# A change to a kernel

A Trainium2 kernel in Tile. Each change is traced through the code before it is run; then its result is given, and at the end why.

## The reference

~~~python
import numpy as np
import jax
import jax.numpy as jnp
def _softmax(x, axis=-1):
    return jax.nn.softmax(x, axis=axis)
def _gelu(x):
    return jax.nn.gelu(x, approximate=True)
def _silu(x):
    return jax.nn.silu(x)
def _sigmoid(x):
    return jax.nn.sigmoid(x)
def _layernorm(x, axis=-1, eps=1e-5):
    m = jnp.mean(x, axis=axis, keepdims=True)
    v = jnp.var(x, axis=axis, keepdims=True)
    return (x - m) / jnp.sqrt(v + eps)
def _scatter_add(tgt, idx, src, axis=0):
    return tgt.at[idx].add(src)
def _segment_sum(src, seg, n):
    return jax.ops.segment_sum(src, seg, n)
kernel_name = 'mk_conv_preact_d2_conv_nhwc768_6fa7ff'
def setup_inputs(seed: int = 0):
    np.random.seed(seed)
    _w = jnp.asarray
    def _rec_inputs():
        import jax
        import jax.numpy as jnp
        _gk = jax.random.key(seed)
        x = -0.0005963 + 1.001 * jax.random.normal(jax.random.fold_in(_gk, 1), (4, 32, 32, 768), jnp.float32)
        return x
    x = _rec_inputs()
    def _L0_conv_setup():
        import jax, jax.numpy as jnp
        import numpy as np
        NUM_HEADS = 12
        def _get_rel_pos(size: int, rel_pos: jnp.ndarray) -> jnp.ndarray:
            coords = jnp.arange(size)[:, None] - jnp.arange(size)[None, :] + (size - 1)
            return rel_pos[coords]
        key = jax.random.key(seed)
        ks = jax.random.split(key, 6)
        C = 768
        hd = C // NUM_HEADS
        H = W = 32
        x = jax.random.normal(ks[0], (4, H, W, C), dtype=jnp.float32)
        Wqkv = jax.random.normal(ks[1], (C, 3 * C), dtype=jnp.float32) * 0.02
        Wproj = jax.random.normal(ks[2], (C, C), dtype=jnp.float32) * 0.02
        bproj = jax.random.normal(ks[3], (C,), dtype=jnp.float32) * 0.02
        rel_pos_h = jax.random.normal(ks[4], (2 * H - 1, hd), dtype=jnp.float32) * 0.02
        rel_pos_w = jax.random.normal(ks[5], (2 * W - 1, hd), dtype=jnp.float32) * 0.02
        return {'x': x, 'Wqkv': Wqkv, 'Wproj': Wproj, 'bproj': bproj, 'rel_pos_h': rel_pos_h, 'rel_pos_w': rel_pos_w}
    _L0_conv_all = _L0_conv_setup()
    _L0_conv_in = {k: v for k, v in _L0_conv_all.items() if k in ('Wqkv', 'Wproj', 'bproj', 'rel_pos_h', 'rel_pos_w', )}
    del _L0_conv_all
    def _L1_conv_setup():
        import jax, jax.numpy as jnp
        import numpy as np
        NUM_HEADS = 12
        def _rel_index(size):
            return jnp.arange(size)[:, None] - jnp.arange(size)[None, :] + (size - 1)
        key = jax.random.key(seed)
        ks = jax.random.split(key, 7)
        B, H, W, C = (192, 14, 14, 768)
        d = C // NUM_HEADS
        L = 2 * 14 - 1
        return {'x': jax.random.normal(ks[0], (B, H, W, C), dtype=jnp.float32), 'qkv_w': jax.random.normal(ks[1], (3 * C, C), dtype=jnp.float32) * 0.02, 'qkv_b': jax.random.normal(ks[2], (3 * C,), dtype=jnp.float32) * 0.02, 'proj_w': jax.random.normal(ks[3], (C, C), dtype=jnp.float32) * 0.02, 'proj_b': jax.random.normal(ks[4], (C,), dtype=jnp.float32) * 0.02, 'rel_pos_h': jax.random.normal(ks[5], (L, d), dtype=jnp.float32) * 0.02, 'rel_pos_w': jax.random.normal(ks[6], (L, d), dtype=jnp.float32) * 0.02}
    _L1_conv_all = _L1_conv_setup()
    _L1_conv_in = {k: v for k, v in _L1_conv_all.items() if k in ('qkv_w', 'qkv_b', 'proj_w', 'proj_b', 'rel_pos_h', 'rel_pos_w', )}
    del _L1_conv_all
    return {
        "x": x,
        "L0_conv_Wqkv": _L0_conv_in["Wqkv"],
        "L0_conv_Wproj": _L0_conv_in["Wproj"],
        "L0_conv_bproj": _L0_conv_in["bproj"],
        "L0_conv_rel_pos_h": _L0_conv_in["rel_pos_h"],
        "L0_conv_rel_pos_w": _L0_conv_in["rel_pos_w"],
        "L1_conv_qkv_w": _L1_conv_in["qkv_w"],
        "L1_conv_qkv_b": _L1_conv_in["qkv_b"],
        "L1_conv_proj_w": _L1_conv_in["proj_w"],
        "L1_conv_proj_b": _L1_conv_in["proj_b"],
        "L1_conv_rel_pos_h": _L1_conv_in["rel_pos_h"],
        "L1_conv_rel_pos_w": _L1_conv_in["rel_pos_w"],
    }
def reference(x, L0_conv_Wqkv, L0_conv_Wproj, L0_conv_bproj, L0_conv_rel_pos_h, L0_conv_rel_pos_w, L1_conv_qkv_w, L1_conv_qkv_b, L1_conv_proj_w, L1_conv_proj_b, L1_conv_rel_pos_h, L1_conv_rel_pos_w):
    import jax
    import jax.numpy as jnp
    def _L0_conv_ref(x, Wqkv, Wproj, bproj, rel_pos_h, rel_pos_w):
        import jax, jax.numpy as jnp
        import numpy as np
        NUM_HEADS = 12
        def _get_rel_pos(size: int, rel_pos: jnp.ndarray) -> jnp.ndarray:
            coords = jnp.arange(size)[:, None] - jnp.arange(size)[None, :] + (size - 1)
            return rel_pos[coords]
        B, H, W, C = x.shape
        hn = NUM_HEADS
        hd = C // hn
        scale = hd ** (-0.5)
        S = H * W
        qkv = x @ Wqkv
        qkv = qkv.reshape(B, S, 3, hn, hd)
        qkv = jnp.transpose(qkv, (2, 0, 3, 1, 4)).reshape(3, B * hn, S, hd)
        q, k, v = (qkv[0], qkv[1], qkv[2])
        Rh = _get_rel_pos(H, rel_pos_h)
        Rw = _get_rel_pos(W, rel_pos_w)
        r_q = q.reshape(B * hn, H, W, hd)
        rel_h = jnp.einsum('bhwc,hkc->bhwk', r_q, Rh)
        rel_w = jnp.einsum('bhwc,wkc->bhwk', r_q, Rw)
        bias = rel_h[..., :, None] + rel_w[..., None, :]
        bias = bias.reshape(B * hn, S, S)
        scores = scale * jnp.einsum('bqc,bkc->bqk', q, k) + bias
        attn = jax.nn.softmax(scores, axis=-1)
        out = jnp.einsum('bqk,bkc->bqc', attn, v)
        out = out.reshape(B, hn, H, W, hd)
        out = jnp.transpose(out, (0, 2, 3, 1, 4)).reshape(B, H, W, C)
        return out @ Wproj + bproj
    def _L1_conv_ref(x, qkv_w, qkv_b, proj_w, proj_b, rel_pos_h, rel_pos_w):
        import jax, jax.numpy as jnp
        import numpy as np
        NUM_HEADS = 12
        def _rel_index(size):
            return jnp.arange(size)[:, None] - jnp.arange(size)[None, :] + (size - 1)
        B, H, W, C = x.shape
        d = rel_pos_h.shape[1]
        nh = C // d
        N = H * W
        scale = jnp.asarray(d, jnp.float32) ** (-0.5)
        qkv = x.reshape(B, N, C) @ qkv_w.T + qkv_b
        qkv = qkv.reshape(B, N, 3, nh, d).transpose(2, 0, 3, 1, 4).reshape(3, B * nh, N, d)
        q, k, v = (qkv[0], qkv[1], qkv[2])
        q = q * scale
        attn = jnp.einsum('bnd,bmd->bnm', q * scale, k)
        Rh = rel_pos_h[_rel_index(H)]
        Rw = rel_pos_w[_rel_index(W)]
        r_q = q.reshape(B * nh, H, W, d)
        rel_h = jnp.einsum('bhwc,hkc->bhwk', r_q, Rh)
        rel_w = jnp.einsum('bhwc,wkc->bhwk', r_q, Rw)
        attn = (attn.reshape(B * nh, H, W, H, W) + rel_h[:, :, :, :, None] + rel_w[:, :, :, None, :]).reshape(B * nh, N, N)
        attn = jax.nn.softmax(attn, axis=-1)
        out = jnp.einsum('bnm,bmd->bnd', attn, v)
        out = out.reshape(B, nh, H, W, d).transpose(0, 2, 3, 1, 4).reshape(B, H, W, C)
        out = out @ proj_w.T + proj_b
        return out
    def _gn(v, G=32, eps=1e-5):
        B_, H_, W_, C_ = v.shape
        g = v.reshape(B_, H_, W_, G, C_ // G)
        m = jnp.mean(g, axis=(1, 2, 4), keepdims=True)
        s = jnp.var(g, axis=(1, 2, 4), keepdims=True)
        return ((g - m) / jnp.sqrt(s + eps)).reshape(v.shape)
    def _ln_c(v, eps=1e-6):
        m = jnp.mean(v, axis=-1, keepdims=True)
        s = jnp.var(v, axis=-1, keepdims=True)
        return (v - m) / jnp.sqrt(s + eps)
    def _ln_t(v, eps=1e-5):
        m = jnp.mean(v, axis=-1, keepdims=True)
        s = jnp.var(v, axis=-1, keepdims=True)
        return (v - m) / jnp.sqrt(s + eps)
    def _to_tokens(v):
        B_, H_, W_, C_ = v.shape
        return v.reshape(B_, H_ * W_, C_)
    def _from_tokens(t, like):
        return t.reshape(like.shape)
    x = x + _L0_conv_ref(_gn(x), L0_conv_Wqkv, L0_conv_Wproj, L0_conv_bproj, L0_conv_rel_pos_h, L0_conv_rel_pos_w)
    x = x + _L1_conv_ref(_gn(x), L1_conv_qkv_w, L1_conv_qkv_b, L1_conv_proj_w, L1_conv_proj_b, L1_conv_rel_pos_h, L1_conv_rel_pos_w)
    return x
~~~

## The kernel

This version passes the check below. Parts that the changes do not touch are left out, as marked.

~~~python
from contextlib import ExitStack
import concourse.bass as bass
import concourse.tile as tile
from concourse import mybir
from concourse._compat import with_exitstack
FP = mybir.dt.float32
AF = mybir.ActivationFunctionType
ALU = mybir.AluOpType
ENGINES = {getattr(mybir.EngineType, e) for e in ("PE", "DVE", "Activation", "Pool", "SP")}
P = 128
B, HW, C = 4, 32, 768
S = HW * HW
NH, D = 12, 64
NC = C // P
NT = S // P
NG, GS = 32, C // 32
EPS = 1e-5
SCALE = D ** -0.5
HALF = 512
LAYERS = 2
NP = NH // 2
FULL = 2 * HW - 1
BIG = 3.0e38
NB = NC // 2
WIDE = HW + 4
ROWS = (slice(0, D), slice(D, P))
UNITS = 35
@with_exitstack
def attention_blocks(ctx: ExitStack, tc: tile.TileContext, a: dict, out: bass.AP):
    nc = tc.nc
    PSUM = bass.MemoryType.PSUM
    const = ctx.enter_context(tc.tile_pool(name="const", bufs=1))
    wpool = ctx.enter_context(tc.tile_pool(name="weights", bufs=1))
    wopool = ctx.enter_context(tc.tile_pool(name="wo", bufs=4))
    upool = ctx.enter_context(tc.tile_pool(name="unit", bufs=UNITS))
    qkpool = ctx.enter_context(tc.tile_pool(name="qk", bufs=2))
    vpool = ctx.enter_context(tc.tile_pool(name="v", bufs=3))
    scpool = ctx.enter_context(tc.tile_pool(name="sc", bufs=6))
    tmppool = ctx.enter_context(tc.tile_pool(name="tmp", bufs=1))
    tbpool = ctx.enter_context(tc.tile_pool(name="tb", bufs=2))
    ptpool = ctx.enter_context(tc.tile_pool(name="pt", bufs=2))
    relpool = ctx.enter_context(tc.tile_pool(name="rel", bufs=3))
    spool = ctx.enter_context(tc.tile_pool(name="sums", bufs=NC // 2))
    small = ctx.enter_context(tc.tile_pool(name="small", bufs=4))
    dram = ctx.enter_context(tc.tile_pool(name="scratch", bufs=1, space=bass.MemoryType.DRAM))
    dram4 = ctx.enter_context(tc.tile_pool(name="scratch4", bufs=5, space=bass.MemoryType.DRAM))
    dram2 = ctx.enter_context(tc.tile_pool(name="scratch2", bufs=2, space=bass.MemoryType.DRAM))
    ps_s = ctx.enter_context(tc.tile_pool(name="ps_s", bufs=2, space=PSUM))
    ps_m = ctx.enter_context(tc.tile_pool(name="ps_m", bufs=2, space=PSUM))
    mid = [dram.tile([C, S], FP, tag=f"mid{b}", name=f"mid{b}") for b in range(B)]
# ... lines 51 to 53 left out
    NI = len(images)
    NPAIR = NI * NP
    def unit(name):
        return upool.tile([P, HALF], FP, tag="u", name=name)
    xn_of = {im: [[None] * NC, [None] * NC] for im in range(NI)}
    w_of, wv_of, wo_of = {}, {}, {}
    def chunk(rows, c):
        return rows.rearrange("(p c) s -> p c s", c=NC)[:, c, :]
    def load_x(im, c, h):
        l, b = images[im]
        xn_of[im][h][c] = unit(f"xn_{im}_{c}_{h}")
        load_half(xn_of[im][h][c], l, b, c, h)
    def load_half(to, l, b, c, h):
        nc.sync.dma_start(out=to, in_=chunk(srcs[l][b], c)[:, h * HALF : (h + 1) * HALF])
    def weights_of(g, name):
        if (g, name) not in w_of:
            n = NC if name in "ac" else NB
            w_of[g, name] = wpool.tile([P, n, P], FP, tag=f"w{name}", name=f"w{name}_{g}")
        return w_of[g, name]
    def load_w(g, name):
        im, pair = divmod(g, NP)
        src = a[f"wqk{images[im][0]}"][pair, "ac".index(name)]
        nc.sync.dma_start(out=weights_of(g, name), in_=src.rearrange("p (c o) -> p c o", c=NC))
    def load_wv(g):
        im, pair = divmod(g, NP)
        w = wpool.tile([P, NC, 2 * P], FP, tag="wv", name=f"wv_{g}")
        wv_of[g] = w, None
        nc.sync.dma_start(
            out=w, in_=a[f"wv{images[im][0]}"][pair // 2].rearrange("p (c o) -> p c o", c=NC)
        )
    def combine(g, stage):
        wa, wc, t1, t2, t4 = (weights_of(g, name) for name in "ac124")
        sub = lambda to, x, y: nc.gpsimd.tensor_tensor(to, x, y, ALU.subtract)
        if stage == 0:
            sub(t1, wc[:, :NB], wa[:, :NB])
            sub(wc[:, :NB], wc[:, NB:], wc[:, :NB])
        else:
            sub(t2, wc[:, NB:], t1)
            sub(t4, wa[:, NB:], t2)
    def combine_values(g, stage):
# ... lines 94 to 100 left out
        else:
            t2 = wpool.tile([P, NB, P], FP, tag="w2", name=f"wv2_{g}")
# ... lines 103 to 105 left out
    same_group = ptpool.tile([P, 2, 4, NT, 2, HW], FP, tag="pt", name="same_group")
# ... lines 107 to 114 left out
    for l in range(LAYERS):
        tab = const.tile([P, 2, 2 * HW], FP, tag=f"tab{l}", name=f"tab{l}")
# ... lines 117 to 135 left out
    for l in range(LAYERS):
        t = const.tile([P, NC], FP, tag=f"bo{l}", name=f"bo{l}")
        nc.sync.dma_start(out=t, in_=a[f"bo{l}"])
        bo.append(t)
    bqkv = const.tile([P, 3, NP], FP, tag="bqkv", name="bqkv")
    nc.sync.dma_start(out=bqkv, in_=a["bqkv1"].rearrange("p (k n) -> p k n", k=3))
    means = const.tile([P, NI, 2], FP, tag="means", name="means")
    half_stats = {}
    def stats(im, c, i, x):
        if im not in half_stats:
            half_stats[im] = small.tile([P, 2 * NC, 6], FP, tag="st", bufs=2, name=f"st_{im}"), set()
        st, done = half_stats[im]
        nc.vector.bn_stats(st[:, 2 * c + i, :], x)
        done.add((c, i))
        if len(done) == 2 * NC:
            nc.vector.bn_aggr(means[:, im, :], st.rearrange("p n s -> p (n s)"))
    def norm_first():
# ... lines 153 to 156 left out
        work = small.tile([P, NC + 2], FP, tag="nrm", bufs=2, name="nrm_0")
        off, part, inv, shift, root, mid = (work[:, k : k + 1] for k in range(6))
        total = ps_m.tile([P, 2, HALF], FP, tag="m", name="groups_0")[:, :, 0]
        spare = ps_m.tile([P, 2, HALF], FP, tag="m", name="spare_0")
        def busy(x):
            nc.tensor.matmul(spare[:, 0, : x.shape[-1]], lhsT=same_group, rhs=x, start=True, stop=True)
# ... lines 163 to 167 left out
        for _ in range(2):
            busy(same_group)
        nc.tensor.matmul(total[:, 1:2], lhsT=same_group, rhs=part, start=True, stop=True)
        for _ in range(4):
# ... lines 172 to 177 left out
        def apply(c, h, scalar):
            x = xn_of[0][h][c]
            if scalar:
                nc.scalar.activation(x, x, AF.Identity, bias=shift, scale=inv)
            else:
                nc.vector.tensor_scalar(x, x, inv, shift, ALU.mult, ALU.add)
        def exponential_table():
            nc.scalar.activation(root, shift, AF.Exp, scale=0.0)
        return apply, exponential_table
    turned = [const.tile([P, HW], FP, tag=f"turned{k}", name=f"turned{k}") for k in range(3)]
    for t in turned:
        nc.gpsimd.memset(t, 0.0)
    def norm(im):
        work = small.tile([P, NC + 2], FP, tag="nrm", bufs=2, name=f"nrm_{im}")
# ... lines 192 to 194 left out
        by_group = lambda x: x.rearrange("p (g k) -> p g k", k=n)
        def spread(to, x):
            total = work[:, : HW // n]
            nc.vector.tensor_reduce(total, by_group(x), mybir.AxisListType.X, ALU.add)
            nc.vector.tensor_scalar(
                by_group(to), total.unsqueeze(2).to_broadcast([P, HW // n, n]), 1.0 / n, None, ALU.mult
            )
        def group_means():
            nc.vector.tensor_copy(w0[:, :2], means[:, im, :])
            nc.vector.transpose(w1, w0)
            spread(w0, w1)
        def squares():
            nc.gpsimd.tensor_tensor(w1, w1, w0, ALU.subtract)
            nc.gpsimd.tensor_tensor(w1, w1, w1, ALU.mult)
        def group_variances():
            spread(w1, w1)
            nc.vector.transpose(w2, w0)
            nc.vector.transpose(w0, w1)
            nc.vector.tensor_scalar(var, w2[:, 1:2], w0[:, 0:1], EPS, ALU.add, ALU.add)
            nc.scalar.activation(inv, var, AF.Sqrt)
        def inverses():
            nc.vector.reciprocal(inv, inv)
            nc.vector.tensor_scalar(shift, w2[:, 0:1], inv, -1.0, ALU.mult, ALU.mult)
        def apply(c, h):
            x = xn_of[im][h][c]
            nc.scalar.activation(x, x, AF.Identity, bias=shift, scale=inv)
        return {6: group_means, 7: group_variances, 0: inverses}, squares, apply
    sum_tiles = {}
    def sums(im, which, c, engine=nc.gpsimd):
        x0, x1 = xn_of[im]
        if which != 1:
            sum_tiles[im, which, c] = spool.tile(
                [P, HALF], FP, tag=f"s{which}", name=f"s{which}_{im}_{c}"
            )
        s = lambda k: sum_tiles[im, k, c]
        to, x, y = {
            1: lambda: (x1[c], x1[c], x1[c + NB]),
            2: lambda: (s(2), x1[c], x0[c]),
            3: lambda: (s(3), x0[c], x1[c]),
            4: lambda: (s(4), x0[c + NB], s(2)),
        }[which]()
        engine.tensor_tensor(to, x, y, ALU.add if which == 1 else ALU.subtract)
    qk_of, v_of, rel_of, t_of = {}, {}, {}, {}
    class Crossed:
        def __init__(self, make):
            self.make, self.parts = make, None
        def part(self):
            self.parts = self.parts or self.make()
            self.last = next(self.parts, None)
        def between(self, scalar=False):
            x = self.last[:, 0:1]
            if scalar:
                nc.scalar.copy(x, x)
                return
            nc.vector.tensor_reduce(x, x, mybir.AxisListType.X, ALU.max)
    def crossed(t, pairs, two, kept=1):
        n = len(pairs)
        for half in range(2):
            for at in range(n):
                at = n - 1 - at if half else at
                for h in range(2):
                    h = h ^ half
                    to, w, x = two(t, pairs[at], h, ROWS[h ^ half])
                    nc.tensor.matmul(
                        to, lhsT=w, rhs=x, start=at == half == 0, stop=at == 0 and half == 1
                    )
            if half == 0:
                yield two(t, pairs[n - 1], 1, slice(0, P))[kept]
    def products(g, kind):
        im, pair = divmod(g, NP)
        wa, wc, t1, t2, t4 = (weights_of(g, name) for name in "ac124")
        x0, x1 = xn_of[im]
        s2, s3, s4 = ([sum_tiles.get((im, k, c)) for c in range(NB)] for k in (2, 3, 4))
        bias = images[im][0] > 0
        if kind == 0:
            for which, tag in enumerate("qk"):
                qk_of[g, which] = qkpool.tile([P, S], FP, tag=tag, name=f"{tag}_{g}")
        q, k = qk_of[g, 0], qk_of[g, 1]
        t = ps_m.tile([P, 2, HALF], FP, tag="m", name=f"pj_{g}_{kind}")
# ... lines 274 to 279 left out
        if kind == 3:
            w, x = ops[0]
            for c in range(NB):
                for h, rows in enumerate(ROWS):
                    nc.tensor.matmul(
                        t[:, h, :], lhsT=w[rows, c, :], rhs=x[c][rows, :],
# ... lines 286 to 295 left out
        kept = qs[1].rearrange("p (a m) -> p a m", a=4)
        def add(to, x, y, which=None):
            if which is None or not bias:
                nc.vector.tensor_tensor(to, x, y, ALU.add)
            else:
                nc.vector.scalar_tensor_tensor(
                    to, x, bqkv[:, which, pair : pair + 1], y, ALU.add, ALU.add
                )
        ts = [turned(x) for x in ts]
        if kind == 0:
            nc.scalar.copy(kept, ts[0])
            add(turned(qs[0]), ts[1], kept, 0)
            early_positions.append(lambda: positions(g, 0))
        elif kind == 1:
            add(ks[0], ts[0], kept)
# ... lines 311 to 315 left out
        else:
            add(ks[0], ts[0], ks[0], 1)
            add(ks[0], ts[1], ks[0])
            if g + 1 < NPAIR:
                later.append(lambda: load_w(g + 1, "c"))
    def values(g, kind):
        im = g // NP
        w, w2 = wv_of[g]
        x0, x1 = xn_of[im]
        s2, s3, s4 = ([sum_tiles.get((im, k, c)) for c in range(NB)] for k in (2, 3, 4))
        if kind in (0, 3):
            v_of[g + kind // 3] = vpool.tile([P, NT, P], FP, tag="v", name=f"v_{g + kind // 3}")
# ... lines 328 to 330 left out
        t = ps_m.tile([P, 2, 4, P], FP, tag="m", name=f"pv_{g}_{kind}")
        if kind == 3:
            for b in blocks:
                for c in range(NB):
                    for h, rows in enumerate(ROWS):
                        nc.tensor.matmul(
                            t[:, h, b, :], lhsT=s4[c][rows, b * P : (b + 1) * P], rhs=w22[rows, c, :],
# ... lines 338 to 352 left out
        ts = [t[:, h] for h in range(2)]
        add = lambda to, x, y: nc.vector.tensor_tensor(to, x, y, ALU.add)
        if kind == 0:
            nc.scalar.copy(y10, ts[0])
# ... lines 357 to 364 left out
        else:
            add(y10, ts[1], y11)
            add(y01, ts[0], y01)
            add(y11, ts[0], y11)
            if g + 2 < NPAIR:
                later.append(lambda: load_wv(g + 2))
    def positions(g, i):
        l = images[g // NP][0]
        q = qk_of[g, 0]
        if i == 0:
            t_of[g] = dram2.tile([2 * P, HALF], FP, tag="tdr", name=f"tdr_{g}")
        ps = ps_m.tile([P, 2, 4, P], FP, tag="m", name=f"tp_{g}_{i}")
# ... lines 377 to 384 left out
        t = tmppool.tile([P, 2 * HW, 2, 4], FP, tag="tmp", name=f"t_{g}_{i}")
        nc.scalar.copy(t, ps[:, :, :, 2 * HW :].rearrange("p h j r -> p r h j"))
        raw = tmppool.tile([P, 2, 4, WIDE], FP, tag="raw", name=f"raw_{g}_{i}")
        first = ps[:, :, 0, 2 * HW - WIDE - 4 * 4 * i : 2 * HW - 4 * 4 * i]
        nc.scalar.copy(
            raw, bass.AP(first.tensor, first.offset, [first.ap[0], first.ap[1], [P - 4, 4], [1, WIDE]])
        )
        return lambda: place_positions(g, i, t, raw)
    def place_positions(g, i, t, raw):
        nc.scalar.dma_start(
            out=t_of[g][i * P : (i + 1) * P, :], in_=t.rearrange("p r h j -> p (r h j)")
        )
        both = relpool.tile([P, 2, 2, 4, HW], FP, tag="rel", name=f"rel_{g}_{i}")
        rel, turned = both[:, 0], both[:, 1].rearrange("p h j r -> p (h j r)")
        rel_of[g, i] = rel, turned
        for y in range(4):
            rows = slice(y * HW, (y + 1) * HW)
            nc.scalar.copy(rel[rows], raw[rows, :, :, WIDE - 1 - HW - y : WIDE - 1 - y])
        later.append(lambda: diagonals(g, i))
    def diagonals(g, i):
        td = t_of[g]
        for y in range(4):
            src = bass.AP(
                td.tensor, td.offset + (i * P + HW * y) * HALF + (HW - 1) * 8,
                [[HALF - 8, HW], [1, 8 * HW]],
            )
            (nc.scalar if y % 2 and not g + i else nc.sync).dma_start(
                out=rel_of[g, i][1][y * HW : (y + 1) * HW], in_=src
            )
    sc_of, st_of, tb_of, pt_of, attn_of = {}, {}, {}, {}, {}
    def biases(g, n):
        (rel, turned), m = rel_of[g, n // 4], n % 4
        turned = turned.rearrange("p (l a h j) -> p h j a l", a=4, h=2, j=4)
        for h in range(2):
            sc = scpool.tile([P, HW, HW], FP, tag="sc", name=f"sc_{g}_{n}_{h}")
            sc_of[g, n, h] = sc
            shape = [P, 4, HW, 8]
            nc.gpsimd.tensor_tensor(
                sc.rearrange("p (a k) (u l) -> p a (k u) l", a=4, l=8),
                rel[:, h, m, :].unsqueeze(1).unsqueeze(3).to_broadcast(shape),
                turned[:, h, m].unsqueeze(2).to_broadcast(shape),
                ALU.add,
            )
    def scores(g, n):
        q, k = qk_of[g, 0], qk_of[g, 1]
        ps = [ps_s.tile([P, S], FP, tag="s", name=f"s_{g}_{n}_{h}") for h in range(2)]
        for i in range(2):
            cols = slice(i * HALF, (i + 1) * HALF)
            for h in range(2):
                rows = slice(h * D, (h + 1) * D)
                nc.tensor.matmul(
                    ps[h][:, cols], lhsT=q[rows, n * P : (n + 1) * P], rhs=k[rows, cols],
                    start=True, stop=True,
                )
        return lambda: exponentials(g, n, ps)
    def exponentials(g, n, ps):
        scale = SCALE if g // NP < B else SCALE * SCALE
        st = small.tile([P, 3, 2], FP, tag="sm", name=f"sm_{g}_{n}")
        st_of[g, n] = st
        for h in range(2):
            sc = sc_of[g, n, h].rearrange("p k j -> p (k j)")
            nc.vector.tensor_tensor_reduce(
                out=sc, in0=ps[h], in1=sc, scale=-scale, scalar=BIG, op0=ALU.add, op1=ALU.min,
                accum_out=st[:, 0, h : h + 1],
            )
            nc.scalar.activation(
                sc, sc, AF.Exp, bias=st[:, 0, h : h + 1], scale=-1.0,
                accum_out=st[:, 1, h : h + 1],
            )
    def divide(g, n):
        st = st_of[g, n]
        last = g + 1 == NPAIR
        nc.vector.reciprocal(st[:, 2, :], st[:, 1, :])
        for h in range(2):
            sc = sc_of[g, n, h].rearrange("p k j -> p (k j)")
            if h == 0 and n in (2, 4) and not last:
                nc.gpsimd.tensor_scalar(sc, sc, st[:, 2, h : h + 1], 1.0, ALU.mult, ALU.mult)
            else:
                nc.scalar.mul(sc, sc, st[:, 2, h : h + 1])
    def turn(g, n):
        tb = tbpool.tile([P, HW, 2, HW], FP, tag="tb", name=f"tb_{g}_{n}")
        for h in range(2):
            nc.vector.transpose(tb[:, :, h, :], sc_of[g, n, h])
        td = dram4.tile([P, S * 2], FP, tag="td", name=f"td_{g}_{n}")
        nc.sync.dma_start(out=td, in_=tb.rearrange("p k h i -> p (k h i)"))
        behind[(2, 1, 1, 0)[n % 4]].append(lambda queue=None: read_back(g, n, td, queue))
    def read_back(g, n, td, queue=None):
        quarter, u = divmod(n, 2)
        if u == 0:
            pt_of[g, quarter] = ptpool.tile(
                [P, 2, 4, NT, 2, HW], FP, tag="pt", name=f"pt_{g}_{quarter}"
            )
        (queue or nc.sync).dma_start(
            out=pt_of[g, quarter][:, u].rearrange("p r k h i -> p r (k h i)"),
            in_=td.rearrange("(r j) (a t) -> (j a) r t", r=4, a=4),
        )
    def weigh(g, quarters):
        if quarters[0] % 2 == 0:
            attn_of.setdefault(g, []).append(unit(f"attn_{g}_{quarters[0] // 2}"))
        n = len(quarters)
        av = ps_m.tile([P, S], FP, tag="m", name=f"av_{g}_{quarters[0]}")[:, : n * 2 * P]
        for at, quarter in enumerate(quarters):
            for k in range(NT):
                for h in range(2):
                    rows = slice(h * D, (h + 1) * D)
                    nc.tensor.matmul(
                        av[rows, at * 2 * P : (at + 1) * 2 * P], lhsT=v_of[g][:, k, rows],
                        rhs=pt_of[g, quarter].rearrange("p n r k h i -> p (n r) k h i")[:, :, k, h, :],
                        start=(k == 0), stop=(k == NT - 1),
                    )
        at = quarters[0] % 2 * 2 * P
        to = attn_of[g][quarters[0] // 2][:, at : at + n * 2 * P]
        im, pair = divmod(g, NP)
        if images[im][0] == 0:
            nc.vector.tensor_copy(to, av)
        else:
            nc.vector.tensor_scalar(to, av, bqkv[:, 2, pair : pair + 1], None, ALU.add)
    CUTS = [0, NC // 2, NC - 1, NC]
    LAST = NI - 1
    tables = {}
    def combined(l, o, stage, held={}):
        if stage == 0:
            tables[l, o] = dram.tile([4, P, NB * P], FP, tag=f"tw{l}_{o}", name=f"tw_{l}_{o}")
            held[l, o] = [unit(f"t{k}_{l}_{o}")[:, : NB * P] for k in range(4)]
            for k, t in enumerate(held[l, o]):
                nc.sync.dma_start(
                    out=t, in_=a[f"wo{l}"][o + k % 2 * NB][:, k // 2 * NB * P : (k // 2 + 1) * NB * P]
                )
            return
        b11, b12, b21, b22 = held[l, o]
        sub = lambda to, x, y: nc.gpsimd.tensor_tensor(to, x, y, ALU.subtract)
        if stage == 1:
            sub(b11, b12, b11)
            sub(b12, b22, b12)
        elif stage == 2:
            sub(b22, b22, b11)
            sub(b21, b21, b22)
        else:
            for k, t in enumerate((b11, b22, b12, b21)):
                nc.sync.dma_start(out=tables[l, o][k], in_=t)
    order = [
        (im, kind, o) for im in range(LAST)
        for kind, o in ("a0", "a1", "a2", "b0", "b1", "b2", "c0", "c1", "d0", "c2", "d1", "d2")
    ]
    order = [(im, kind, int(o)) for im, kind, o in order]
    order_of = {group: at for at, group in enumerate(order)}
    out_weights = {}
    def fetch_out(at):
        if at >= len(order):
            if at < len(order) + 2:
                fetch(3 + 4 * (at - len(order)))
            return
        im, kind, o = order[at]
        l = images[im][0]
        raw = lambda k: a[f"wo{l}"][o + k % 2 * NB][:, k // 2 * NB * P : (k // 2 + 1) * NB * P]
        made = lambda k: tables[l, o][k - 1]
        out_weights[im, kind, o] = []
        for k, src in enumerate({
            "a": lambda: (raw(0), made(3)), "b": lambda: (raw(2), made(2)),
            "c": lambda: (made(1), made(4)), "d": lambda: (raw(3),),
        }[kind]()):
            w = wopool.tile([P, NB, P], FP, tag="wo", name=f"wo_{im}_{kind}{o}_{k}")
            nc.sync.dma_start(out=w, in_=src.rearrange("p (c o) -> p c o", o=P))
            out_weights[im, kind, o].append(w)
    s3_of, kept_x, kept_y = {}, {}, {}
    def out_sums(im, which, c):
        part = lambda k, i: attn_of[im * NP + k * NB + c][i]
        if which == 3:
            s3_of[im, c] = unit(f"os3_{im}_{c}")
        to, x, y, op = {
            3: lambda: (s3_of[im, c], part(0, 0), part(0, 1), ALU.subtract),
            1: lambda: (part(0, 1), part(0, 1), part(1, 1), ALU.add),
            2: lambda: (part(0, 0), part(0, 1), part(0, 0), ALU.subtract),
            4: lambda: (part(1, 0), part(1, 0), part(0, 0), ALU.subtract),
        }[which]()
        nc.gpsimd.tensor_tensor(to, x, y, op)
    def out_product(im, kind, o):
        l = images[im][0]
        ws = out_weights[im, kind, o]
        half = lambda p, i: [attn_of[im * NP + p * NB + c][i] for c in range(NB)]
        t = ps_m.tile([P, 2, HALF], FP, tag="m", name=f"o{kind}_{im}_{o}")
        if kind == "d":
            for c in range(NB):
                for h, rows in enumerate(ROWS):
                    nc.tensor.matmul(
                        t[:, h, :], lhsT=ws[0][rows, c, :], rhs=half(1, 0)[c][rows],
# ... lines 571 to 581 left out
        t0, t1 = t[:, 0, :], t[:, 1, :]
        add = lambda to, x, y: nc.vector.tensor_tensor(to, x, y, ALU.add)
        def with_bias(to, x, y, o):
            nc.vector.scalar_tensor_tensor(to, x, bo[l][:, o : o + 1], y, ALU.add, ALU.add)
        if kind == "a":
            kept_x[o], kept_y[o] = unit(f"ox_{im}_{o}"), unit(f"oy_{im}_{o}")
            nc.vector.tensor_copy(kept_x[o], t0)
            add(kept_y[o], t1, kept_x[o])
        elif kind == "b":
            x, y, r = kept_x[o], kept_y[o], unit(f"or_{im}_{o}_0")
            with_bias(r, t0, x, o)
            add(x, t1, x)
            add(y, t1, y)
            complete(im, o, 0, r, 4 if o == 2 else 1)
        elif kind == "c":
            x, y, r = kept_x[o], kept_y[o], unit(f"or_{im}_{o}_1")
            add(x, t0, x)
            with_bias(r, t1, y, o)
# ... lines 600 to 607 left out
        at = order_of[im, kind, o]
        ahead_by = {"d0": (2, 3), "c2": (3,), "d1": (), "d2": (2,)}
        for k in ahead_by.get(f"{kind}{o}", (2,)):
            early.append(lambda k=k: fetch_out(at + k))
    def complete(im, o, i, r, delay):
        l, b = images[im]
        if im + 1 == LAST and delay > 4:
            delay = 2
        def load():
            res = unit(f"res_{im}_{o}_{i}")
            load_half(res, l, b, o, i)
            at_sums.setdefault(here[0] + 1, []).append(lambda: add(res))
        def add(res):
            nc.gpsimd.tensor_tensor(res, res, r, ALU.add)
            at_start.setdefault(here[0] + 1, []).append(lambda: store(res))
        def store(res):
            nc.sync.dma_start(out=chunk(dsts[l][b], o)[:, i * HALF : (i + 1) * HALF], in_=res)
            if l + 1 < LAYERS:
                at_stats.setdefault(here[0], []).append(lambda: stats(im + B, o, i, res))
        at_start.setdefault(here[0] + delay, []).append(load)
    at_start, at_sums, at_stats, here = {}, {}, {}, [0]
    parts = [(o, i) for o in range(NC) for i in range(2)]
    res_of, sum_of = {}, {}
    fetched = [0, 0]
    def fetch(upto):
        l, b = images[LAST]
        while fetched[0] <= min(upto, len(parts) - 1):
            o, i = parts[fetched[0]]
            if i == 0:
                w = wopool.tile([P, NB, P], FP, tag="wo", name=f"wo_{LAST}_{o}")
                nc.sync.dma_start(
                    out=w, in_=a[f"wo{l}"][o][:, : NB * P].rearrange("p (c o) -> p c o", o=P)
                )
                for c in range(NB):
                    wo_of[LAST, o, c] = w[:, c, :]
            res_of[o, i] = unit(f"res_{LAST}_{o}_{i}")
            load_half(res_of[o, i], l, b, o, i)
            fetched[0] += 1
    def fetch_last():
        l = images[NI - 1][0]
        src = a[f"wo{l}"].rearrange("o p (c k) -> c p o k", c=NC)
        for c in range(NC // 2, NC):
            if c + 1 < NC:
                w = weights_of(NPAIR, "ac"[c - NC // 2])
            else:
                w = wpool.tile([P, NC, 2 * P], FP, tag="wv", name=f"w_last_{c}")[:, :, :P]
            nc.sync.dma_start(out=w, in_=src[c])
            for o in range(NC):
                wo_of[NI - 1, o, c] = w[:, o, :]
    def project_out_two(o):
        t = ps_m.tile([P, 2, HALF], FP, tag="m", name=f"oo_{o}")
        yield from crossed(t, range(NB), lambda t, c, i, rows: (
            t[:, i, :], wo_of[LAST, o, c][rows], attn_of[LAST * NP + c][i][rows],
        ))
        for i in range(2):
            put_result(0, o, i, t[:, i, :])
    def project_out(p, o, i):
        c0, c1 = CUTS[p : p + 2]
        t = ps_m.tile([P, S], FP, tag="m", name=f"o_{p}_{o}_{i}")[:, :HALF]
        for c in range(c0, c1):
            nc.tensor.matmul(
                t, lhsT=wo_of[LAST, o, c], rhs=attn_of[LAST * NP + c][i],
                start=(c == c0), stop=(c == c1 - 1),
            )
            if c < c1 - 1:
                yield True
        put_result(p, o, i, t)
        yield True
    def put_result(p, o, i, t):
        l, b = images[LAST]
        if p == 0:
            sum_of[o, i] = to = res_of[o, i]
            nc.vector.scalar_tensor_tensor(to, t, bo[l][:, o : o + 1], to, ALU.add, ALU.add)
        else:
            to = sum_of[o, i]
            nc.vector.tensor_tensor(to, t, to, ALU.add)
        if p == 2:
            nc.sync.dma_start(out=chunk(dsts[l][b], o)[:, i * HALF : (i + 1) * HALF], in_=to)
        if p == 0 and i == 1:
            fetch(2 * o + 9)
    early, later, early_positions = [], [], []
    behind = [[], [], [], []]
    def run(todo):
        while todo:
            todo.pop(0)()
    def prepare(g):
        first, kinds = (g - 1, (1, 2)) if g % 2 else (g, (0, 3))
        groups = {f"G{kind}": Crossed(lambda kind=kind: products(g, kind)) for kind in range(4)}
        for k, kind in enumerate(kinds):
            groups[f"V{k}"] = Crossed(lambda kind=kind: values(first, kind))
        return groups
# ... lines 699 to 702 left out
    def out_groups(g):
        im, pair = divmod(g, NP)
        plan = out_plan[pair]
        if im == LAST and pair >= 4:
            make = [lambda o=o: project_out_two(o) for o in range(2)] if pair == 4 else [None, None]
        else:
# ... lines 709 to 711 left out
            make = [
                (lambda name=name: out_product(at, name[0], int(name[1]))) if name else None
                for name in plan if name is not None
            ]
        groups = [make_one and Crossed(make_one) for make_one in make]
        if len(groups) == 2:
            groups.append(groups[1])
        return dict(zip(("O0", "O1", "O next"), groups))
    def put_out(p, groups):
        return [(project_out(p, at // 2, at % 2), CUTS[p + 1] - CUTS[p]) for at in groups]
    def take(groups, n):
        while groups and n > 0:
            group, count = groups[0]
            if next(group, None) is None:
                groups.pop(0)
            else:
                groups[0] = (group, count - 1)
                n -= 1
        while groups and groups[0][1] == 0:
            for _ in groups.pop(0)[0]:
                pass
    streams = [(0, n) for n in range(6)] + [(1, 3), (1, 4), (2, 4), (2, 5), (3, 2), (3, 3)]
    loads = {
        (3, 5): ((0, 0),), (3, 6): ((0, 3),), (4, 0): ((0, 1), (0, 4)), (4, 1): ((1, 0), (1, 1), (0, 2)),
        (4, 2): ((1, 3), (1, 4), (0, 5)), (4, 3): ((1, 2), (1, 5)),
    }
    streams = {at: divmod(k, 2) for k, at in enumerate(streams)}
    out_sum_steps = {
        (4, 1): (0, 3, 0), (4, 2): (0, 3, 1), (4, 3): (0, 3, 2), (5, 2): (0, 1, 0), (5, 4): (0, 1, 1),
        (0, 3): (1, 1, 2), (0, 1): (1, 2, 0), (0, 2): (1, 2, 1), (0, 4): (1, 2, 2),
    }
    combining = {}
    for k in range(LAYERS * NB):
        for stage in range(4):
            combining.setdefault(NT + 4 * k + stage + (stage > 0), []).append((k // NB, k % NB, stage))
    applies = {
        1: ((0, 0), (0, 3)), 2: ((0, 1), (0, 4)), 3: ((1, 0), (1, 1), (0, 2)),
        4: ((1, 3), (1, 4), (0, 5)), 5: ((1, 2), (1, 5)),
    }
    sum_steps = {
        (4, 4): ((3, 0), (3, 1)),
        (4, 5): ((1, 0), (2, 0), (4, 0)),
        (4, 6): ((1, 1), (2, 1), (4, 1)),
        (4, 7): ((3, 2), (1, 2)),
        (5, 0): ((2, 2),),
        (5, 1): ((4, 2),),
    }
    with tc.manual_schedule(engines=ENGINES):
        apply, exponential_table = norm_first()
        for stage in range(2):
            combine(0, stage)
        for h in range(2):
            for c in range(NB):
                apply(c, h, False)
                apply(c + NB, h, True)
        exponential_table()
        for c in range(NB):
            sums(0, 3, c, nc.vector)
        for which in (1, 4):
            for c in range(NB):
                if which == 4:
                    sums(0, 2, c, nc.vector)
                sums(0, which, c)
        now = prepare(0)
        def both(*names):
            for name in names:
                now[name].part()
            for name in names:
                now[name].between(scalar="G0" in names)
            for name in names:
                now[name].part()
# ... lines 783 to 786 left out
        later.pop(0)()
        for stage in range(2):
            combine_values(0, stage)
        load_w(1, "a")
        now["G3"].part()
# ... lines 792 to 810 left out
        before = {"V3": now["V1"]}
        units = [(g, n) for g in range(NPAIR) for n in range(NT)]
        for at, (g, n) in enumerate(units):
            im, pair = divmod(g, NP)
            end = im == LAST
            here[0] = at
            if n == 0:
                now = dict(ahead) if g + 1 < NPAIR else {}
                ahead = prepare(g + 2) if g + 2 < NPAIR else {}
                if g + 1 < NPAIR:
                    now.update(out_groups(g))
                now["O1 previous"], now["V3"] = before.get("O next"), before.get("V3")
                now["G0 next"] = ahead.get("G0")
                before = now
                if pair == 3 and not end:
                    stages, squares, apply = norm(im + 1)
                todo = []
                if g + 1 == NPAIR:
                    fetch_last()
                    todo = put_out(0, range(4, 12)) + put_out(1, range(12))
                    todo += put_out(2, range(0, 12, 2))
            shares = [3, 6, 0, 6, 6, 6, 0, 6]
            if not end:
                for h, c in loads.get((pair, n), ()):
                    load_x(im + 1, c, h)
            if (pair, n) in streams and im + 1 < B:
                c, i = streams[pair, n]
                x = unit(f"stream_{im + 1}_{c}_{i}")
                load_half(x, 0, im + 1, c, i)
                at_stats.setdefault(at + 2, []).append(
                    lambda im=im, c=c, i=i, x=x: stats(im + 1, c, i, x)
                )
            for part in combining.get(at, []):
                if part[2] % 3 == 0:
                    combined(*part)
            if (pair, n) == (4, 0) and im == 0:
                fetch_out(0)
                fetch_out(1)
            if n == 3 and 0 < g + 1 < NPAIR - 1:
                later.append(lambda: load_w(g + 2, "a"))
            if n not in (2, 6) or at == 2:
                for group in held:
                    group.between()
                held = []
            run(at_start.pop(at, []))
            run(early)
            early, later = later, early
            if at + 2 < len(units):
                biases(*units[at + 2])
            if pair == 2 and n < NB and im:
                out_sums(im - 1, 4, n)
            exps = scores(*units[at + 1]) if at + 1 < len(units) else None
            if n == 7:
                placing = []
            if n == 7 and g + 1 < NPAIR:
                placing.append(positions(g + 1, 1))
            if exps:
                exps()
            if n in (2, 7):
                run(placing)
            run(behind[0])
            behind.append(behind.pop(0))
            if (pair, n) in ((3, 7), (4, 0)) and not end:
                stages[n]()
            pieces = [now[name] for name in (plans[pair % 2] if g else first_plan).get(n, ()) if now.get(name)]
            if n == 0 and len(pieces) == 2:
                pieces.insert(0, None)
            def run_part(k):
                if k < len(pieces) and pieces[k]:
                    group = pieces[k]
                    started = group.parts is not None
                    group.part()
                    if not started and group.last is not None:
                        held.append(group)
            run_part(0)
            turn(g, n)
# ... lines 887 to 896 left out
            if at + 1 < len(units):
                divide(*units[at + 1])
            if n in (0, 1) and g + 1 < NPAIR:
                combine(g + 1, n)
            if n in (3, 5) and pair % 2 and g + 1 < NPAIR:
                combine_values(g + 1, n // 4)
            if pair == 4 and not end:
                for h, c in applies.get(n, ()):
                    apply(c, h)
            if not end:
                for which, c in sum_steps.get((pair, n), ()):
                    sums(im + 1, which, c)
            if (pair, n) in out_sum_steps:
                back, which, c = out_sum_steps[pair, n]
                if 0 <= im - back < LAST:
                    out_sums(im - back, which, c)
            for part in combining.get(at, []):
                if part[2] % 3:
                    combined(*part)
            run(at_sums.pop(at, []))
            run(at_stats.pop(at, []))
            if (pair, n) == (3, 6) and not end:
                stages[n]()
                squares()
# ... lines 921 to 927 left out
            if n == 6:
                weigh(g, (0, 1))
            elif n == 2 and g:
                weigh(g - 1, (2, 3))
        for reads in behind:
# ... lines 933 to 935 left out
        for quarter in (2, 3):
            weigh(NPAIR - 1, (quarter,))
        todo = put_out(2, range(1, 12, 2))
        take(todo, len(todo))
# ... lines 940 to 943 left out
):
# ... lines 945 to 947 left out
    def by_pair(w):
        w = w.reshape(P, NC, 3, NP, P)[:, :, :2]
        return w.transpose(3, 2, 0, 1, 4).reshape(NP, 2, P, NC * P)
    def by_two(w):
        w = w[:, 2 * C :].reshape(P, NC, NP // 2, 2 * P)
        return w.transpose(2, 0, 1, 3).reshape(NP // 2, P, NC * 2 * P)
    def by_output(w):
        return w.reshape(NC, P, P, NC).transpose(3, 1, 0, 2).reshape(NC, P, NC * P)
    def table(r):
        r = np.asarray(r)[::-1].T
        return np.concatenate([r, r], axis=0)
    arrays = {
# ... lines 960 to 965 left out
        "wo1": by_output(np.asarray(L1_conv_proj_w).T),
        "bqkv1": np.asarray(L1_conv_qkv_b).reshape(3 * NP, P).T,
        "bo0": np.asarray(L0_conv_bproj).reshape(P, NC),
        "bo1": np.asarray(L1_conv_proj_b).reshape(P, NC),
# ... lines 970 to 976 left out
    aps = {n: nc.dram_tensor(f"in_{n}", v.shape, FP, kind="ExternalInput").ap() for n, v in arrays.items()}
    out = nc.dram_tensor("out", (B, C, S), FP, kind="ExternalOutput").ap()
# ... lines 979 to 984 left out
~~~

## The check

Each version is built for the chip and then run in the instruction-level simulator with its race detector on. The run must end, and the outputs must be finite and agree with the reference within bounds. A version can fail by a data race, a semaphore race, a deadlock, NaN or inf, wrong values, a read of memory that it has not written, or a refusal by the build. The simulator fills memory that was never written with NaN and refuses most reads of bytes that still belong to an earlier tile. Tile gives a tile its slot at its first write; tiles of one tag take their slots in the order in which the code first writes them, while other ready work may be reordered; a deadlock over slots is found when the kernel is built.

## Change 1, to the kernel above

~~~diff
--- before.py
+++ after.py
@@ -453,14 +453,10 @@
             )
     def divide(g, n):
         st = st_of[g, n]
-        last = g + 1 == NPAIR
         nc.vector.reciprocal(st[:, 2, :], st[:, 1, :])
         for h in range(2):
             sc = sc_of[g, n, h].rearrange("p k j -> p (k j)")
-            if h == 0 and n in (2, 4) and not last:
-                nc.gpsimd.tensor_scalar(sc, sc, st[:, 2, h : h + 1], 1.0, ALU.mult, ALU.mult)
-            else:
-                nc.scalar.mul(sc, sc, st[:, 2, h : h + 1])
+            nc.scalar.mul(sc, sc, st[:, 2, h : h + 1])
     def turn(g, n):
         tb = tbpool.tile([P, HW, 2, HW], FP, tag="tb", name=f"tb_{g}_{n}")
         for h in range(2):
@@ -522,6 +518,23 @@
         else:
             for k, t in enumerate((b11, b22, b12, b21)):
                 nc.sync.dma_start(out=tables[l, o][k], in_=t)
+    def single(l, o, which):
+        if (l, o) not in tables:
+            tables[l, o] = dram.tile([4, P, NB * P], FP, tag=f"tw{l}_{o}", name=f"tw_{l}_{o}")
+        raw = lambda k: a[f"wo{l}"][o + k % 2 * NB][:, k // 2 * NB * P : (k // 2 + 1) * NB * P]
+        made = lambda k: tables[l, o][k - 1]
+        x, y = (unit(f"t{k}_{l}_{o}_{which}")[:, : NB * P] for k in range(2))
+        for to, at in zip((x, y), {
+            1: lambda: (raw(1), raw(0)), 2: lambda: (raw(3), made(1)),
+            4: lambda: (raw(2), made(2)), 3: lambda: (raw(3), raw(1)),
+        }[which]()):
+            nc.sync.dma_start(out=to, in_=at)
+        at_sums.setdefault(here[0] + 2, []).append(
+            lambda: nc.gpsimd.tensor_tensor(x, x, y, ALU.subtract)
+        )
+        at_start.setdefault(here[0] + 3, []).append(
+            lambda: nc.sync.dma_start(out=made(which), in_=x)
+        )
     order = [
         (im, kind, o) for im in range(LAST)
         for kind, o in ("a0", "a1", "a2", "b0", "b1", "b2", "c0", "c1", "d0", "c2", "d1", "d2")
@@ -741,9 +754,14 @@
         (0, 3): (1, 1, 2), (0, 1): (1, 2, 0), (0, 2): (1, 2, 1), (0, 4): (1, 2, 2),
     }
     combining = {}
-    for k in range(LAYERS * NB):
-        for stage in range(4):
-            combining.setdefault(NT + 4 * k + stage + (stage > 0), []).append((k // NB, k % NB, stage))
+    for k in range(NB):
+        for stage, after in enumerate((0, 2, 3, 4)):
+            combining.setdefault(NT + 2 + 10 * k + after, []).append((0, k, stage))
+    singles = [(0, 3), (1, 3), (2, 3), (0, 1), (0, 2), (0, 4), (1, 1), (1, 2), (2, 1), (2, 2), (1, 4), (2, 4)]
+    singles = {
+        ((3 + k // 6) * NP + p) * NT + n: made
+        for k, (made, (p, n)) in enumerate(zip(singles, 2 * [(0, 1), (0, 4), (1, 2), (2, 4), (3, 2), (4, 0)]))
+    }
     applies = {
         1: ((0, 0), (0, 3)), 2: ((0, 1), (0, 4)), 3: ((1, 0), (1, 1), (0, 2)),
         4: ((1, 3), (1, 4), (0, 5)), 5: ((1, 2), (1, 5)),
@@ -843,6 +861,8 @@
             for part in combining.get(at, []):
                 if part[2] % 3 == 0:
                     combined(*part)
+            if at in singles:
+                single(LAYERS - 1, *singles[at])
             if (pair, n) == (4, 0) and im == 0:
                 fetch_out(0)
                 fetch_out(1)
~~~

### Trace

1. Hunks in order.
- `divide`: the Pool `tensor_scalar` branch goes, and every normalisation is `nc.scalar.mul` on the `sc` tiles.
- New `single(l, o, which)`: two `unit` tiles (tag "u", 35 slots), two sync DMAs in, a Pool subtract at unit +2, and a sync DMA into `tables[l, o][which - 1]` at unit +3.
- `combining`: layer 0 only, at units 10+10k plus 0, 2, 3, 4.
- `singles`: a map from unit index to `(o, which)` for layer 1.
- Loop: `if at in singles: single(...)`, placed after the combining loop and before `fetch_out` and `run(at_start.pop(at, []))`.

2. `divide`. For h = 0, n = 2 and 4, the old branch multiplied `sc` by `st[:, 2, h]` and 1.0. The new line multiplies by the same [P, 1] scalar on ScalarE. Both operands are SBUF fp32, which is legal there. The reciprocal on VectorE precedes it, and Tile derives that wait from the access to `st`. The values are unchanged.

3. Does `single` compute the same four tables? The old code made b11 = raw1−raw0 (slot 0), b12 = raw3−raw1 (slot 2), b22 = raw3−T1 (slot 1) and b21 = raw2−T2 (slot 3).
- which 1: raw(1)−raw(0), slot 0.
- which 2: raw(3)−made(1), slot 1.
- which 4: raw(2)−made(2), slot 3.
- which 3: raw(3)−raw(1), slot 2.
The algebra agrees. The closures bind `x`, `y`, `made` and `which` per call, so there is no late-binding fault. The Pool subtract has SBUF operands only. `x` and `y` are [P, 384], matching each [P, NB * P] source.

4. Layer 0 schedule by hand. k = 0 gives stages at 10, 12, 13, 14; k = 1 at 20, 22, 23, 24; k = 2 at 30, 32, 33, 34. `fetch_out(0)` and `fetch_out(1)` run at unit 32 (pair 4, n 0) and read made(3) for o = 0 and o = 1, stored at 14 and 24. Group a2 reads made(3) for o = 2, stored at 34. It is fetched after the a0 product, which needs the last s3 sum from unit 35. Those reads follow their writes.

5. Slots for layer 0. At unit 34 the old xn (up to 12), new xn (10), attn (7), one s3 and four table units come to at most 34 of 35. The four are then stored by sync DMAs issued in that unit, ahead of the next loads. The printed lines show no cycle here.

6. Unit indices of `singles`, with NP = 6 and NT = 8. The first six use image 3, base 144:
- (0,3) at 145, (1,3) at 148, (2,3) at 154.
- (0,1) at 164, (0,2) at 170, (0,4) at 176.
The second six use image 4, base 192:
- (1,1) at 193, (1,2) at 196, (2,1) at 202.
- (2,2) at 212, (1,4) at 218, (2,4) at 224.
Each store is queued for three units later.

7. For o = 0, who writes the made tables before they are read? which 1 is called at 164 and stored at 167; which 2 reads made(1) at 170. Its own store is at 173, and which 4 reads made(2) at 176. Each read follows the write in code order, and the DRAM tile's dependency tracking carries the wait.

8. For o = 2: which 1 is stored at 205 and read at 212; which 2 is stored at 215 and read at 224. This also holds.

9. For o = 1 the gap is exactly three units. which 1 is called at 193, where `at_start.setdefault(here[0] + 3, [])` puts its store under 196. which 2 is called at 196. Which comes first inside unit 196? The loop runs `if at in singles: single(LAYERS - 1, *singles[at])`, then `fetch_out`, then later `run(at_start.pop(at, []))`. Inside `single`, `nc.sync.dma_start(out=to, in_=at)` is traced immediately, with `at` = `made(1)` = `tables[1, 1][0]`. The store into that slice is traced only afterwards, by `run`.

10. Could anything else have filled `tables[1, 1][0]`? `tables[1, 1]` was created at 148 by `single(1, 1, 3)`, whose store at 151 covers only index 2. `combined` now handles layer 0 alone, so its four-slice store no longer reaches layer 1. The dram pool has a tag of its own per table. The slice has no earlier writer.

11. Could Tile reorder the store before the read? Dependencies follow traced accesses: the read comes first and the store becomes a write-after-read that waits for it. The engines are also under `manual_schedule`. The DMA into `y` therefore always takes unwritten DRAM, which the simulator has filled with NaN.

12. Consequence: at 198 Pool computes raw(3) − y and at 199 stores it as made(2) for o = 1. `fetch_out` for image 4, group b1, loads it, and which 4 at 218 derives another table from it. NaN would then reach `out_product` and the outputs if the read itself were not stopped.

13. Remaining place: the unit pool in images 3 and 4. A single holds two slots where the streams of images 0 to 2 held zero to three, for example two against none at pair 1 n 2 and at pair 4 n 0. At pair 4 n 3 the printed tiles come to 12 + 12 + 8 + 2 + 1 = 35 before the store frees one, if all the old xn remain live. The exact count depends on `out_plan`, which is left out, and on the `complete` calls, most of which are left out, so a slot deadlock is possible but not shown.

14. Ranking. The read of `tables[1, 1][0]` at unit 196, before its only store in the same unit, is certain on every schedule. The slot shortage is only possible. NaN in later values is the same fault seen downstream. The forecast is a read of memory never written, met in image 4.

Verdict before the run: it reads memory that it has not written, or goes out of bounds (chance of passing: 4 in 100).

### Result

The version produced NaN or inf.

~~~text
NonfiniteError: tw_1_1_10465 has 49152 nan elements, 100%
~~~

## Trying a fix

Steps 9 and 10 found it: `tw_1_1` in the message is `tables[1, 1]`, and its 49152 NaN elements are one unwritten [128, 384] slice, `made(1)`. The repair must trace unit 196's queued store before that unit's `single` read.

~~~diff
--- before.py
+++ after.py
@@ -862,6 +862,4 @@
                 if part[2] % 3 == 0:
                     combined(*part)
-            if at in singles:
-                single(LAYERS - 1, *singles[at])
             if (pair, n) == (4, 0) and im == 0:
                 fetch_out(0)
@@ -874,4 +872,6 @@
                 held = []
             run(at_start.pop(at, []))
+            if at in singles:
+                single(LAYERS - 1, *singles[at])
             run(early)
             early, later = later, early
~~~

At 196 the store of `made(1)` is now traced before its read, so Tile makes the read wait. The other gaps between dependent singles are six units or more. The failing version got past the build, and the move traces stores before the two new `unit` tiles, so slot pressure should not grow. What remains is the altered order of `unit` first writes against queued residual loads, and any later fault that the NaN hid. Chance of passing: 88 in 100.

The patched version passed the check.

The pass confirms that unit 196's store of `made(1)` now precedes its read, and that the build finds no slot deadlock in this order. The patch cures the fault and keeps every line of the change except the position of the call. It takes the call behind whatever stores and loads `at_start` holds for each of the twelve units in `singles`, though only 196 needed it. The patched version was not run on a chip.

## Why change 1 failed

A traced read is ordered behind the writes to the same bytes that are traced before it, and behind no later one. The rule comes from dependency tracking by traced accesses, which cannot know that a store still waiting in `at_start` is meant to come first.

Before the change, `combined` took each difference from tiles held in SBUF. No table was read back from DRAM to make another.

A chip would be harmed too. By the code the DMA would fetch whatever the scratch DRAM held, and the tables for `which` 2 and 4 of o = 1 would be built from it.

The trace in hindsight. The cause was right: step 9 decided it by setting the immediate load against the queued store, and step 10 excluded any earlier writer. Recounted, units 145 to 224 and the three-unit gap hold. Step 14 and the verdict named a read of memory never written, while the check reported the same fault under its NaN or inf heading, so the kind of failure was missed.

Step 13 rested partly on the left-out `out_plan`. The failing version already got through the build to a failure over values, so its slot doubt was no deadlock there. The patched version makes the same calls in the same units, later within each, and was built too. Its pass also supports, in the simulator, the conclusions of steps 2, 3, 4, 7 and 8. No run showed NaN reaching an output, which step 12 foresaw only if the read itself were not stopped; the message names only a scratch table.

To carry over. When a change splits a chain into steps queued for later units, compare each reader's unit with its producer's store. A reader in an earlier unit comes too soon; where the two are equal, read the loop body to see whether the direct call or the queue's `run` comes first.
